# Dropping the unused key transposes at the end of each sequence and reordering the early and boundary steps on TensorE and ScalarE

A Trainium2 kernel in raw Bass, reviewed for correctness before it was run.

## The reference

~~~python
import numpy as np
import jax
import jax.numpy as jnp
def _softmax(x, axis=-1):
    return jax.nn.softmax(x, axis=axis)
def _gelu(x):
    return jax.nn.gelu(x, approximate=True)
def _silu(x):
    return jax.nn.silu(x)
def _sigmoid(x):
    return jax.nn.sigmoid(x)
def _layernorm(x, axis=-1, eps=1e-05):
    m = jnp.mean(x, axis=axis, keepdims=True)
    v = jnp.var(x, axis=axis, keepdims=True)
    return (x - m) / jnp.sqrt(v + eps)
def _scatter_add(tgt, idx, src, axis=0):
    return tgt.at[idx].add(src)
def _segment_sum(src, seg, n):
    return jax.ops.segment_sum(src, seg, n)
kernel_name = 'mk_seq_postln_d1_jaxref_r4_55e439'
def setup_inputs(seed: int=0):
    np.random.seed(seed)
    _w = jnp.asarray
    def _L0_attn_setup():
        import jax, jax.numpy as jnp
        import numpy as np
        B, T, D = (1, 512, 256)
        H, S, LV = (16, 64, 12)
        HD = D // H
        NEG = -1e+30
        def _level_matrix(length, num_levels):
            t = np.arange(length)
            xor = t[:, None] ^ t[None, :]
            lv = np.zeros((length, length), dtype=np.int32)
            for k in range(num_levels - 1):
                lv += (xor >= 1 << k).astype(np.int32)
            return jnp.asarray(lv)
        def _forward(x, Wq, Wk, Wv, Wdl, Wdt, Wout, A_log, dt_bias, Lp, ln_g, ln_b):
            Bb, Tt, Dd = x.shape
            Q = (x @ Wq.T).reshape(Bb, Tt, H, S)
            K = (x @ Wk.T).reshape(Bb, Tt, H, S)
            V = (x @ Wv.T).reshape(Bb, Tt, H, HD)
            dl = (x @ Wdl.T).reshape(Bb, Tt, H, LV)
            A = -jnp.exp(A_log)
            dt = jax.nn.softplus(x @ Wdt.T + dt_bias)
            g = A[None, None, :] * dt
            Lam = jax.nn.softplus(Lp[None, None] * dl)
            cg = jnp.cumsum(g, axis=1)
            diff = cg[:, :, None, :] - cg[:, None, :, :]
            tri = np.tril(np.ones((Tt, Tt), dtype=bool))
            decay = jnp.exp(jnp.where(tri[None, :, :, None], diff, NEG))
            levels = _level_matrix(Tt, LV)
            lam_ts = jnp.take_along_axis(Lam[:, :, :, None, :], levels[None, :, None, :, None], axis=-1)[..., 0]
            scores = jnp.einsum('bthd,bshd->bhts', Q, K) * S ** (-0.5)
            Wmat = scores * jnp.transpose(decay, (0, 3, 1, 2)) * jnp.transpose(lam_ts, (0, 2, 1, 3))
            Y = jnp.einsum('bhts,bshd->bthd', Wmat, V).reshape(Bb, Tt, H * HD)
            o = Y @ Wout.T + x
            mu = o.mean(-1, keepdims=True)
            var = ((o - mu) ** 2).mean(-1, keepdims=True)
            return (o - mu) * jax.lax.rsqrt(var + 1e-05) * ln_g + ln_b
        ks = jax.random.split(jax.random.key(seed), 8)
        n = jax.random.normal
        w = 0.02
        return {'x': n(ks[0], (B, T, D), jnp.float32), 'Wq': n(ks[1], (H * S, D), jnp.float32) * w, 'Wk': n(ks[2], (H * S, D), jnp.float32) * w, 'Wv': n(ks[3], (H * HD, D), jnp.float32) * w, 'Wdl': n(ks[4], (H * LV, D), jnp.float32) * w, 'Wdt': n(ks[5], (H, D), jnp.float32) * w, 'Wout': n(ks[6], (D, H * HD), jnp.float32) * w, 'A_log': jnp.log(jnp.arange(1, H + 1, dtype=jnp.float32)), 'dt_bias': n(ks[7], (H,), jnp.float32), 'Lp': jnp.ones((H, LV), jnp.float32), 'ln_g': jnp.ones((D,), jnp.float32), 'ln_b': jnp.zeros((D,), jnp.float32)}
    _L0_attn_in = _L0_attn_setup()
    def _L0_ffn_setup():
        import jax, jax.numpy as jnp
        import numpy as np
        from jax import lax
        T, B, I, M, O = (64, 64, 256, 256, 256)
        def _xavier(key, shape):
            fan_out, fan_in = shape
            limit = float(np.sqrt(6.0 / (fan_in + fan_out)))
            return jax.random.uniform(key, shape, jnp.float32, -limit, limit)
        key = jax.random.key(seed)
        ks = jax.random.split(key, 9)
        x = jax.random.normal(ks[0], (T, B, I), jnp.float32)
        return {'x': x, 'wf': _xavier(ks[1], (M, I)), 'uf': _xavier(ks[2], (M, M)), 'bf': jnp.zeros((M,), jnp.float32), 'wi': _xavier(ks[3], (M, I)), 'ui': _xavier(ks[4], (M, M)), 'bi': jnp.zeros((M,), jnp.float32), 'wc': _xavier(ks[5], (M, I)), 'uc': _xavier(ks[6], (M, M)), 'bc': jnp.zeros((M,), jnp.float32), 'wo': _xavier(ks[7], (O, I)), 'uo': _xavier(ks[8], (O, M)), 'bo': jnp.zeros((O,), jnp.float32), 'in_c': jnp.zeros((M,), jnp.float32)}
    _L0_ffn_in = _L0_ffn_setup()
    _d = {'L0_attn_x': _L0_attn_in['x'], 'L0_attn_Wq': _L0_attn_in['Wq'], 'L0_attn_Wk': _L0_attn_in['Wk'], 'L0_attn_Wv': _L0_attn_in['Wv'], 'L0_attn_Wdl': _L0_attn_in['Wdl'], 'L0_attn_Wdt': _L0_attn_in['Wdt'], 'L0_attn_Wout': _L0_attn_in['Wout'], 'L0_attn_A_log': _L0_attn_in['A_log'], 'L0_attn_dt_bias': _L0_attn_in['dt_bias'], 'L0_attn_Lp': _L0_attn_in['Lp'], 'L0_attn_ln_g': _L0_attn_in['ln_g'], 'L0_attn_ln_b': _L0_attn_in['ln_b'], 'L0_ffn_wf': _L0_ffn_in['wf'], 'L0_ffn_uf': _L0_ffn_in['uf'], 'L0_ffn_bf': _L0_ffn_in['bf'], 'L0_ffn_wi': _L0_ffn_in['wi'], 'L0_ffn_ui': _L0_ffn_in['ui'], 'L0_ffn_bi': _L0_ffn_in['bi'], 'L0_ffn_wc': _L0_ffn_in['wc'], 'L0_ffn_uc': _L0_ffn_in['uc'], 'L0_ffn_bc': _L0_ffn_in['bc'], 'L0_ffn_wo': _L0_ffn_in['wo'], 'L0_ffn_uo': _L0_ffn_in['uo'], 'L0_ffn_bo': _L0_ffn_in['bo'], 'L0_ffn_in_c': _L0_ffn_in['in_c']}
    _x0 = _d['L0_attn_x']
    _d['L0_attn_x'] = jax.random.normal(jax.random.fold_in(jax.random.key(seed), 1), (2, 2048, 256), dtype=_x0.dtype)
    del _x0
    return _d
def reference(L0_attn_x, L0_attn_Wq, L0_attn_Wk, L0_attn_Wv, L0_attn_Wdl, L0_attn_Wdt, L0_attn_Wout, L0_attn_A_log, L0_attn_dt_bias, L0_attn_Lp, L0_attn_ln_g, L0_attn_ln_b, L0_ffn_wf, L0_ffn_uf, L0_ffn_bf, L0_ffn_wi, L0_ffn_ui, L0_ffn_bi, L0_ffn_wc, L0_ffn_uc, L0_ffn_bc, L0_ffn_wo, L0_ffn_uo, L0_ffn_bo, L0_ffn_in_c):
    def _L0_attn_ref(x, Wq, Wk, Wv, Wdl, Wdt, Wout, A_log, dt_bias, Lp, ln_g, ln_b):
        import jax, jax.numpy as jnp
        import numpy as np
        B, T, D = (1, 512, 256)
        H, S, LV = (16, 64, 12)
        HD = D // H
        NEG = -1e+30
        def _level_matrix(length, num_levels):
            t = np.arange(length)
            xor = t[:, None] ^ t[None, :]
            lv = np.zeros((length, length), dtype=np.int32)
            for k in range(num_levels - 1):
                lv += (xor >= 1 << k).astype(np.int32)
            return jnp.asarray(lv)
        def _forward(x, Wq, Wk, Wv, Wdl, Wdt, Wout, A_log, dt_bias, Lp, ln_g, ln_b):
            Bb, Tt, Dd = x.shape
            Q = (x @ Wq.T).reshape(Bb, Tt, H, S)
            K = (x @ Wk.T).reshape(Bb, Tt, H, S)
            V = (x @ Wv.T).reshape(Bb, Tt, H, HD)
            dl = (x @ Wdl.T).reshape(Bb, Tt, H, LV)
            A = -jnp.exp(A_log)
            dt = jax.nn.softplus(x @ Wdt.T + dt_bias)
            g = A[None, None, :] * dt
            Lam = jax.nn.softplus(Lp[None, None] * dl)
            cg = jnp.cumsum(g, axis=1)
            diff = cg[:, :, None, :] - cg[:, None, :, :]
            tri = np.tril(np.ones((Tt, Tt), dtype=bool))
            decay = jnp.exp(jnp.where(tri[None, :, :, None], diff, NEG))
            levels = _level_matrix(Tt, LV)
            lam_ts = jnp.take_along_axis(Lam[:, :, :, None, :], levels[None, :, None, :, None], axis=-1)[..., 0]
            scores = jnp.einsum('bthd,bshd->bhts', Q, K) * S ** (-0.5)
            Wmat = scores * jnp.transpose(decay, (0, 3, 1, 2)) * jnp.transpose(lam_ts, (0, 2, 1, 3))
            Y = jnp.einsum('bhts,bshd->bthd', Wmat, V).reshape(Bb, Tt, H * HD)
            o = Y @ Wout.T + x
            mu = o.mean(-1, keepdims=True)
            var = ((o - mu) ** 2).mean(-1, keepdims=True)
            return (o - mu) * jax.lax.rsqrt(var + 1e-05) * ln_g + ln_b
        return _forward(x, Wq, Wk, Wv, Wdl, Wdt, Wout, A_log, dt_bias, Lp, ln_g, ln_b)
    def _L0_ffn_ref(x, wf, uf, bf, wi, ui, bi, wc, uc, bc, wo, uo, bo, in_c):
        import jax, jax.numpy as jnp
        import numpy as np
        from jax import lax
        T, B, I, M, O = (64, 64, 256, 256, 256)
        def _xavier(key, shape):
            fan_out, fan_in = shape
            limit = float(np.sqrt(6.0 / (fan_in + fan_out)))
            return jax.random.uniform(key, shape, jnp.float32, -limit, limit)
        batch = x.shape[1]
        c0 = jnp.broadcast_to(in_c, (batch, in_c.shape[0]))
        def step(c, xt):
            ft = jax.nn.sigmoid(xt @ wf.T + c @ uf.T + bf)
            it = jax.nn.sigmoid(xt @ wi.T + c @ ui.T + bi)
            gt = jnp.tanh(xt @ wc.T + c @ uc.T + bc)
            c = ft * c + it * gt
            return (c, None)
        c_final, _ = lax.scan(step, c0, x)
        h = jnp.tanh(jnp.einsum('tbi,oi->tbo', x, wo) + c_final @ uo.T + bo)
        return h
    x = L0_attn_x
    x = _layernorm(x + _L0_attn_ref(x, L0_attn_Wq, L0_attn_Wk, L0_attn_Wv, L0_attn_Wdl, L0_attn_Wdt, L0_attn_Wout, L0_attn_A_log, L0_attn_dt_bias, L0_attn_Lp, L0_attn_ln_g, L0_attn_ln_b), axis=-1)
    x = _layernorm(x + _L0_ffn_ref(x, L0_ffn_wf, L0_ffn_uf, L0_ffn_bf, L0_ffn_wi, L0_ffn_ui, L0_ffn_bi, L0_ffn_wc, L0_ffn_uc, L0_ffn_bc, L0_ffn_wo, L0_ffn_uo, L0_ffn_bo, L0_ffn_in_c), axis=-1)
    return x
_drawn_inputs = setup_inputs
def setup_inputs(seed=0):
    import zlib
    import numpy as np
    out = dict(_drawn_inputs(seed))
    spreads = {'L0_attn_Lp': (1.0, 0.2),
     'L0_attn_ln_g': (1.0, 0.2),
     'L0_attn_ln_b': (0.0, 0.1),
     'L0_ffn_bf': (0.0, 0.1),
     'L0_ffn_bi': (0.0, 0.1),
     'L0_ffn_bc': (0.0, 0.1),
     'L0_ffn_bo': (0.0, 0.1),
     'L0_ffn_in_c': (0.0, 0.1)}
    factors = {}
    for name, (base, spread) in spreads.items():
        noise = np.random.default_rng([zlib.crc32(name.encode()), seed]).standard_normal(out[name].shape)
        drawn = base * np.exp(spread * noise) if base else spread * noise
        out[name] = jnp.asarray(drawn.astype(out[name].dtype))
    for name, factor in factors.items():
        out[name] = (out[name] * factor).astype(out[name].dtype)
    return out
~~~

## The kernel before

This version passed the check below.

Parts that the change does not touch are left out, as marked.

~~~python
import numpy as np
import concourse.bass as bass
from concourse import mybir
from contextlib import ExitStack
P = 128
F32 = mybir.dt.float32
F32R = mybir.dt.float32r
ALU = mybir.AluOpType
ACT = mybir.ActivationFunctionType
AX = mybir.AxisListType
H = 16
LV = 12
NL = LV + 1
NT = 4096
NC = NT // P
CB = 16
NSG = NC // 2
NG = 4 * NC
NEG = -1.0e30
LN2_64 = 64.0 * float(np.log(2.0))
TINY = 2.0 ** -64
EPS = 1e-5
C_TRI, C_ONE, C_ID = 0, 128, 256
C_M8, C_EPS, C_HALF, C_AT, C_CT = 384, 416, 417, 418, 930
C_END = 1442
B_LP, B_BI, B_AL, B_G, B_B, B_BO = 0, 208, 416, 432, 688, 944
B_END = 1200
WF, WI, WC, UF, UI, UC, WO, UO = range(8)
def bc(ap, axis, n):
    shape = list(ap.shape)
    shape.insert(axis, n)
    return ap.unsqueeze(axis).broadcast_to(shape)
STEPS = range(-3, NG + 13)
FIRST_FFN = NG - 1
def token_jobs(s):
    out = []
    for d, j in ((12, 7), (0, 0), (0, 1), (1, 2), (3, 8), (5, 3), (7, 4), (8, 5)):
        n = s + 11 - d
        if n % 8 == 0 and (0 if j == 7 else 1) <= n // 8 < NSG:
            out.append((n // 8, j))
    return out
def project_jobs(s):
    sg, j = (s + 9) // 8, (s + 9) % 8
    return [(sg, j)] if 1 <= sg < NSG else []
def project_bank(j):
    return 1 if j % 4 == 0 else 0
def chunk_at(s, d):
    return (s - d) // 4 if s >= d and (s - d) % 4 == 0 and (s - d) // 4 < NC else None
def split_x_at(s):
    return (s + 13) // 8 if s % 8 == 3 and 2 <= (s + 13) // 8 < NSG else None
def misc_jobs(s):
    out = []
    if 0 <= s < NG:
        ci, cc = s // 4, (s // 4) % CB
        if s % 4 == 0:
            out += [("keys", ci, 0), ("keys", ci, 1)]
        if s % 4 == 1 and cc:
            out += [("inter", ci, 0), ("inter", ci, 1)]
        if s % 4 == 3 and cc < CB - 1:
            out += [("state", ci, 0)]
    for sg, j in token_jobs(s):
        if j == 3:
            out += [("cgt", sg, 0)]
        if j == 5:
            out += [("cft", sg, 0)]
    for sg, j in token_jobs(s):
        if j == 0:
            out += [("tok", sg, 0), ("tok", sg, 1)]
    return out
MISC = {}
for _s in range(-4, NG):
    for _job in misc_jobs(_s) if _s > -4 else [("tok", 0, 0), ("tok", 0, 1), ("cgt", 0, 0), ("cft", 0, 0)]:
        MISC[_job] = (len(MISC) % 2, len(MISC) // 2)
INTER = {ci: n for n, ci in enumerate([c for c in range(NC) if c % CB])}
STATE = {ci: n for n, ci in enumerate([c for c in range(NC) if c % CB < CB - 1])}
MERGE = {ci: n for n, ci in enumerate([c for c in STATE if c % 4 == 3])}
def runs(cc):
    out = []
    for l in [l for l in range(4) if cc >> l & 1]:
        if out and out[-1][0] + out[-1][2] == l:
            out[-1][2] += 1
        else:
            out.append([l, bin(cc & (1 << l) - 1).count("1"), 1])
    return out
def ffn_groups():
    def g0(blk, mt):
        return [("x", blk, 0, mt, n) for n in range(3)]
    def g1(blk):
        return [u for n in range(3) for u in (("x", blk, 1, 1, n), ("c", blk, 1, n))]
    out = [[("t", 0, 0), ("t", 0, 1)], g0(0, 0), g0(0, 1)]
    for blk in range(4):
        x, c = [[(k, blk) + ((1,) if k == "x" else ()) + (0, n) for n in range(3)] for k in "xc"]
        if blk == 0:
            out += [x, c]
        else:
            out += [x[0:2] + [("o", 4 * blk - 2)] + x[2:3] + c[0:1] + [("o", 4 * blk - 1)] + c[1:3]]
        if blk < 3:
            g, a = g1(blk), g0(blk + 1, 1)
            out += [[("t", blk + 1, 0)], g[0:4] + [("t", blk + 1, 1)] + g[4:6], g0(blk + 1, 0)]
            out += [[("o", 4 * blk)] + a[0:2] + [("o", 4 * blk + 1)] + a[2:3]]
    return out + [[("h", h, n) for h in range(2) for n in range(3)], [("o", n) for n in range(12, 18)]]
GROUPS = ffn_groups()
UNITS = [u for g in GROUPS for u in g]
TURN = {u[1:]: n for n, u in enumerate([u for u in UNITS if u[0] == "t"])}
YUSE = {u: n for n, u in enumerate([u for u in UNITS if u[0] == "t" or (u[0] == "o" and u[1] < 16)])}
LAST = {12: (3, 6), 13: (4, 5), 14: (7, 0), 15: (1, 2)}
def units_at(s):
    n = s - FIRST_FFN
    return [] if n < 0 else [u for g in (GROUPS[n:] if s == STEPS[-1] else GROUPS[n:n + 1]) for u in g]
def program(nc, x, xT, wqk, wtok, wout, wffn, cst, bcv, fv, out):
    ctx = ExitStack()
    with ctx:
        scr = nc.dram_tensor("scr", (8, 8, 2, 128), F32, kind="Internal").ap()
        def sb(name, shape, dt=F32):
            return ctx.enter_context(nc.sbuf_tensor(name, shape, dt))
        def sem(name):
            return ctx.enter_context(nc.semaphore(name))
        banks = [ctx.enter_context(nc.psum_tensor(f"bank{i}", [P, 512], F32)) for i in range(8)]
        XP, YB, MB = banks[1:5], banks[5], banks[6:8]
        xs = sb("xs", [P, NC, 256])
        wH, wL = [sb(n, [P, 2, 2048], F32R) for n in ("wH", "wL")]
        wtH, wtL = [sb(n, [P, 2, 464], F32R) for n in ("wtH", "wtL")]
        xt = [sb(f"xt{i}", [P, 2, 256]) for i in range(2)]
        wo = sb("wo", [P, 2, 256])
        cs = sb("cs", [P, C_CT])
        bv = sb("bv", [P, B_END])
        fvs = sb("fvs", [P, 8])
        yt = sb("yt", [P, 256])
        oo = sb("oo", [P, 256])
        x1 = sb("x1", [P, 256])
        st1 = sb("st1", [P, 6])
        mv1 = sb("mv1", [P, 2])
        lr1 = sb("lr1", [P, 1])
        rs1 = sb("rs1", [P, 1])
        st2 = sb("st2", [P, 6])
        mv2 = sb("mv2", [P, 2])
        lr2 = sb("lr2", [P, 1])
        rs2 = sb("rs2", [P, 1])
        b0 = sb("b0", [P, 2, 3])
        c0H, c0L = [sb(n, [P, 2, 2], F32R) for n in ("c0H", "c0L")]
        mv3 = sb("mv3", [P, NC, 2])
        rs3 = sb("rs3", [P, NC])
        lr3 = sb("lr3", [P, NC])
        nm3 = sb("nm3", [P, NC])
        nb3 = sb("nb3", [P, NC])
        first = ExitStack()
        def sb1(name, shape, dt=F32):
            return first.enter_context(nc.sbuf_tensor(name, shape, dt))
# ... lines 149 to 162 left out
        C = sb1("C", [P, H, 32])
        CT = [sb1(f"CT{i}", [P, 512]) for i in range(2)]
        AT = [sb1(f"AT{i}", [P, 4, 128]) for i in range(2)]
        QT = [QT0, sb1("QT1", [P, 8, 256])]
        KT = [KT0, sb1("KT1", [P, 8, 256])]
# ... lines 168 to 170 left out
        S = sb1("S", [P, 4, 4, 48])
        E = sb1("E", [P, H, 128])
        Vw = [sb1(f"Vw{i}", [P, 2, 256]) for i in range(2)]
        V = [sb1(f"V{i}", [P, 2, 384]) for i in range(3)]
        W = sb1("W", [P, H, 128])
# ... lines 176 to 187 left out
        def turned(blk, k):
            return banks[4 + k] if blk or not k else banks[6]
        wt0 = W[:, :, :].rearrange("p h t -> p (h t)")[:, 0:928].rearrange("p (k n) -> p k n", k=2)
        w0 = [t[:, :, :].rearrange("p m t -> p (m t)") for t in (QT[1], KT[1])]
# ... lines 192 to 225 left out
        def wcol(n, mt=None):
            return slice(256 * n + 128 * mt, 256 * n + 128 * mt + 128) if mt is not None else slice(256 * n, 256 * n + 256)
        block = ctx.enter_context(nc.Block())
        @block.sync
# ... lines 230 to 294 left out
        def _(e):
# ... lines 296 to 299 left out
            def mm3(o, aH, aL, bH, bL, start, stop):
                mm(o, aH, bH, start, False)
                mm(o, aH, bL, False, False)
                return mm(o, aL, bH, False, stop)
            def exponents(ci):
                b = ci % 2
                e.wait_ge(d_ct, ci + 1)
# ... lines 307 to 325 left out
            def weigh(ci, u):
# ... lines 327 to 342 left out
                y.then_inc(p_y, 1)
            def keys(ci):
                c, b = ci % 2, (ci // 2) % 2
                if c == 0:
                    e.wait_ge(a_qk, 8 * (ci // 2) + 8)
                for n in range(2):
                    m, u = MISC["keys", ci, n]
                    if u:
                        e.wait_ge(m_free[m], u)
# ... lines 352 to 354 left out
            def inter(ci):
                cc, c, b = ci % CB, ci % 2, (ci // 2) % 2
                if ci - 1 in MERGE:
                    e.wait_ge(d_S, MERGE[ci - 1] + 1)
# ... lines 359 to 361 left out
                for k in range(2):
                    m, u = MISC["inter", ci, k]
                    e.wait_ge(m_free[m], u)
                for l, i, w in runs(cc):
                    for i in range(i, i + w):
                        for o in range(2):
# ... lines 368 to 383 left out
            def state(ci):
                sg, c, b = ci // 2, ci % 2, (ci // 2) % 2
                m, u = MISC["state", ci, 0]
                e.wait_ge(m_free[m], u)
                km, ku = MISC["keys", ci, 0]
                e.wait_ge(m_free[km], ku + 1)
                km, ku = MISC["keys", ci, 1]
                e.wait_ge(m_free[km], ku + 1)
                e.wait_ge(g_vw, sg + 1)
# ... lines 393 to 399 left out
            def out_proj(ci):
# ... lines 401 to 405 left out
                t.then_inc(p_op, 1)
            def decays(sg):
                m, u = MISC["cgt", sg, 0]
                e.wait_ge(d_gg, sg + 1)
# ... lines 410 to 452 left out
            def project(sg, j):
# ... lines 454 to 456 left out
                if sg == 1:
                    if j < 4:
                        e.wait_ge(d_wl, 3 + 2 * (j % 2))
                    else:
                        e.wait_ge(g_wl, 2 + 2 * (j % 2))
                if not project_bank(j):
                    e.wait_ge(a_qk, 8 * sg + (j - 1 if j % 4 == 1 else j))
                elif sg > 1 or j:
# ... lines 465 to 482 left out
            def turn_block(blk, t):
                e.wait_ge(d_x2, 16 * t + 4 * blk + 4)
                if blk == 0 and t == 0:
                    e.wait_ge(d_w, 4 * NC)
                for k in range(2):
                    use = YUSE["t", blk, t]
                    if use:
                        e.wait_ge(d_y[k], use)
                    elif k == 1:
                        e.wait_ge(m_free[0], len([m for m, u in MISC.values() if m == 0]))
                    if blk == 1 and t == 0 and k == 1:
                        e.wait_ge(d_oo, NC)
                    for q in range(4):
                        y = tr(turned(blk, k)[:, 128 * q:128 * q + 128], xs[:, 16 * t + 4 * blk + q, 128 * k:128 * k + 128])
                    y.then_inc(p_turn, 1)
            def gate_x(blk, t, mt, n):
                y, idx = blk % 2, 4 * blk + 2 * t + mt
                if idx >= 2:
                    e.wait_ge(a_g, 3 * (idx - 2) + n + 1)
                elif n == 0:
                    e.wait_ge(d_b0, 1)
                if n == 0:
                    e.wait_ge(d_y[1], YUSE["t", blk, t] + 1)
                if idx == 1 and n == 1:
                    e.wait_ge(d_y[1], 2)
                if idx == 1 and n == 2:
                    e.wait_ge(m_free[1], len([m for m, u in MISC.values() if m == 1]))
                for k in range(2):
                    c = wcol(WF + n, mt)
                    m = mm3(ring[mt][n][:, :], wH[:, k, c], wL[:, k, c], yH[t][y][:, k, :], yL[t][y][:, k, :],
                            k == 0, k == 1 and not t)
                if not t:
                    m.then_inc(p_gate, 1)
            def gate_c(blk, mt, n):
                y = blk % 2
                if n == 0 and mt == 0:
                    e.wait_ge(g_c1l, 2 * blk + 2)
                for k in range(2):
                    c = wcol(UF + n, mt)
                    m = mm3(ring[mt][n][:, :], wH[:, k, c], wL[:, k, c], c1H[y][:, k, :], c1L[y][:, k, :],
                            False, k == 1)
                m.then_inc(p_gate, 1)
            def gate_h(h, n):
                r = slice(256 * h, 256 * h + 256)
                e.wait_ge(a_g, 3 * (13 + h) + n + 1)
                for k in range(2):
                    c = wcol(WF + n, 1)
                    mm3(ring[1 - h][n][:, 0:256], wH[:, k, c], wL[:, k, c], yH[1][1][:, k, r], yL[1][1][:, k, r],
                        k == 0, False)
                for k in range(2):
                    c = wcol(UF + n, 1)
                    m = mm3(ring[1 - h][n][:, 0:256], wH[:, k, c], wL[:, k, c], c1H[1][:, k, r], c1L[1][:, k, r],
                            False, k == 1)
                m.then_inc(p_gate, 1)
            def outputs(n):
                blk, q = n // 4, n % 4
                y, use = blk % 2, YUSE["o", n]
                c = slice(128 * q, 128 * q + 128)
                Ba, Bb = [banks[i] for i in LAST.get(n, (4, 5))]
                if n in (12, 14, 15):
                    e.wait_ge(a_g, 48 if n == 12 else 51)
                else:
                    e.wait_ge(d_y[1], use if n < 12 else use - 1)
                for t in range(2):
                    for k in range(2):
                        m = mm3(Bb[:, 256 * t:256 * t + 256], yH[t][y][:, k, c], yL[t][y][:, k, c],
                                wH[:, k, wcol(WO)], wL[:, k, wcol(WO)], k == 0, k == 1)
                m.then_inc(p_o, 1)
                if blk < 3:
                    e.wait_ge(g_c2l, 2 * blk + 2)
                else:
                    e.wait_ge(d_c2l, 2 if n < 14 else 3)
                for k in range(2):
                    m = mm3(Ba[:, 0:256], c2H[y][:, k, c], c2L[y][:, k, c], wH[:, k, wcol(UO)], wL[:, k, wcol(UO)],
                            k == 0, k == 1)
                m.then_inc(p_o, 1)
            e.wait_ge(g_ng, 1)
            zeros = ng[:, :, :, :].rearrange("p c q h -> p (c q h)")
            for _ in range(11):
                mm(banks[0][:, 0:256], zeros[:, 0:128], zeros)
            first_tokens()
            for j in range(5):
                first_project(j)
            e.wait_ge(l_cst, 16)
            decays(0)
            for j in range(5, 8):
                first_project(j)
            turn_coefs(0)
            for s in STEPS:
                ci, n = s // 4, s % 4
                if 0 <= ci < NC and n == 0:
                    exponents(ci)
                if (c1 := chunk_at(s, 4)) is not None:
                    weigh(c1, 0)
                    weigh(c1, 1)
                if 0 <= ci < NC:
                    if n == 0:
                        keys(ci)
                    if n == 1:
                        scores(ci, 0)
                        scores(ci, 1)
                        if ci in INTER:
                            inter(ci)
                if (c1 := chunk_at(s, 6)) is not None:
                    out_proj(c1)
                for sg, j in token_jobs(s):
                    if j == 3:
                        decays(sg)
                for sg, j in project_jobs(s):
                    project(sg, j)
                if n == 3 and ci in STATE:
                    state(ci)
                for sg, j in token_jobs(s):
                    if j == 5:
                        turn_coefs(sg)
                for sg, j in token_jobs(s):
                    if j == 0:
                        tokens(sg)
                if s == FIRST_FFN - 1:
                    first_bias()
                for u in units_at(s):
                    if u[0] == "x":
                        gate_x(*u[1:])
                    elif u[0] == "c":
                        gate_c(*u[1:])
                    elif u[0] == "h":
                        gate_h(*u[1:])
                    elif u[0] == "t":
                        turn_block(*u[1:])
                    elif u[1] < 16:
                        outputs(u[1])
        @block.scalar
        def _(e):
            def act(o, i, f, **kw):
                return e.activation(o, i, f, **kw)
            def split_x(sg):
                i = sg % 2
                e.wait_ge(l_xt[sg % 2], xt_landed(sg))
                if sg >= 3:
                    e.wait_ge(p_proj, 8 * (sg - 2) + 8)
                act(xH[i][:, :, :], xt[sg % 2][:, :, :], ACT.Copy).then_inc(a_xh, 1)
            def split_wq(i):
                e.wait_ge(l_wq[i], 32)
                c = slice(512 * i, 512 * i + 512)
                for k in range(2):
                    act(wH[:, k, c], w0[k][:, c], ACT.Copy).then_inc(a_wh, 1)
            def project(sg, j):
                n = 5 * (j % 2) if sg == 0 else project_bank(j)
                b, q = sg % 2, j % 2 == 0
                m0 = j if q else 8 + j - 1
                src = banks[n][:, :].rearrange("p (m t) -> p m t", m=2)
                e.wait_ge(p_proj, 8 * sg + j + 1)
                if sg == 1 and j == 0:
                    e.wait_ge(d_wl, 5)
                    e.wait_ge(g_wl, 4)
                if sg >= 2 and j == 0:
                    e.wait_ge(p_sc, 4 * (sg - 2) + 4)
                if q:
                    act(QT[b][:, m0:m0 + 2, :], src, ACT.Copy, scale=0.125).then_inc(a_qk, 1)
                else:
                    act(KT[b][:, m0 - 8:m0 - 6, :], src, ACT.Copy).then_inc(a_qk, 1)
            def tokens(sg, j):
                b = sg % 2
                if j == 0:
                    for c in range(2):
                        m, u = MISC["tok", sg, c]
                        e.wait_ge(d_pre, 2 * sg + c + 1)
                        if sg < 3 and c == 0:
                            e.wait_ge(g_v0, sg + 1)
                        if sg >= 3 and c == 0:
                            e.wait_ge(p_y, 4 * (sg - 3) + 4)
                        for u in range(2):
                            v = act(V[sg % 3][:, c, 192 * u:192 * u + 192].rearrange("p (n o d) -> p o n d", n=4, o=3)[:, 0:3:2],
                                    MB[m][:, 128 * u:128 * u + 128].rearrange("p (o n d) -> p o n d", o=2, n=4), ACT.Copy)
                        v.then_inc(m_free[m], 1)
                if j == 1:
                    e.wait_ge(d_abs, sg + 1)
                    act(t2[:, :, :], t1[:, :, :], ACT.Exp, scale=-1.0).then_inc(a_u, 1)
                    e.wait_ge(a_u, sg + 1)
                    act(t3[:, :, :], t2[:, :, :], ACT.Ln, bias=1.0).then_inc(a_l1, 1)
                    e.wait_ge(a_l1, sg + 1)
                    act(t4[:, :, :], t3[:, :, :], ACT.Exp, scale=-1.0).then_inc(a_lw, 1)
                if j == 8:
                    e.wait_ge(d_tm, sg + 1)
                    act(t2[:, :, :], t1[:, :, :], ACT.Ln).then_inc(a_ln, 1)
                if j == 4:
                    e.wait_ge(d_ll, sg + 1)
                    if sg >= 2:
                        m, u = MISC["state", max(c for c in STATE if c < 2 * sg - 2), 0]
                        e.wait_ge(m_free[m], u + 1)
                    if sg >= 1:
                        e.wait_ge(g_vw, sg)
                    act(dv[:, :, :], dcol[:, :, :], ACT.Exp).then_inc(a_dv, 1)
                    for e2 in range(2):
                        r = slice(64 * e2, 64 * e2 + 64)
                        act(dec[b][r, :, :], cgt[r, 32:64].rearrange("p (c e q) -> p c e q", c=2, e=2)[:, :, e2, :],
# ... lines 679 to 693 left out
            def exps(ci):
# ... lines 695 to 697 left out
                for q in range(4):
                    act(E[:, :, 32 * q:32 * q + 32], XP[q][:, :].rearrange("p (h t) -> p h t", h=H), ACT.Exp).then_inc(a_e, 1)
            def keys(ci):
                for n in range(2):
                    m, u = MISC["keys", ci, n]
                    e.wait_ge(p_kt, 2 * ci + n + 1)
                    if ci - 1 in STATE and n == 0:
                        e.wait_ge(p_st, STATE[ci - 1] + 1)
                    act(Kt[:, 512 * n:512 * n + 512], MB[m][:, :], ACT.Copy).then_inc(m_free[m], 1)
            def split_ffn(n):
# ... lines 708 to 714 left out
                    e.wait_ge(p_turn, 2 * TURN[blk, t] + k + 1)
                    if blk >= 2 and k == 0:
                        e.wait_ge(p_o, 2 * (4 * (blk - 2) + 4))
                    act(yH[t][i][:, k, :], turned(blk, k)[:, :], ACT.Copy).then_inc(a_yh, 1)
            def gate(blk, t, mt, n):
                y, idx = blk % 2, 4 * blk + 2 * t + mt
                e.wait_ge(p_gate, 3 * idx + n + 1)
                if n == 0:
                    if idx == 0:
                        e.wait_ge(d_b0, 1)
                    if blk or t:
                        p = 2 * blk + mt - (0 if t else 2)
                        if t:
                            e.wait_ge(d_c1, 2 * blk + mt + 1)
                        else:
                            e.wait_ge(d_c2, p + 1)
                            e.wait_ge(a_c2, p + 1)
                            e.wait_ge(g_c2l, p + 1)
                bias = fvs[:, 3 * mt + n:3 * mt + n + 1] if t else b0[:, mt, n:n + 1]
                act(gb[mt][n][:, :], ring[mt][n][:, :], ACT.Tanh if n == 2 else ACT.Sigmoid, bias=bias).then_inc(a_g, 1)
                if n < 2:
                    return
                if t == 0:
                    e.wait_ge(d_c1, 2 * blk + mt + 1)
                    if blk >= 2 and mt == 0:
                        e.wait_ge(p_gate, 12 * (blk - 2) + 12)
                    act(c1H[y][:, mt, :], c1[y][:, mt, :], ACT.Copy).then_inc(a_c1, 1)
                else:
                    e.wait_ge(d_c2, 2 * blk + mt + 1)
                    if blk >= 2 and mt == 0:
                        e.wait_ge(p_o, 2 * (4 * (blk - 2) + 4))
                    act(c2H[y][:, mt, :], gb[mt][1][:, :], ACT.Copy).then_inc(a_c2, 1)
            def gate_h(h, n):
                r = slice(256 * h, 256 * h + 256)
                e.wait_ge(p_gate, 45 + 3 * h + n + 1)
                if h == 0 and n == 0:
                    e.wait_ge(d_c1, 8)
                act(gb[1][n][:, r], ring[1 - h][n][:, 0:256], ACT.Tanh if n == 2 else ACT.Sigmoid,
                    bias=fvs[:, 3 + n:4 + n]).then_inc(a_g, 1)
                if n == 2:
                    e.wait_ge(d_c2, 8 + h)
                    act(c2H[1][:, 1, r], gb[1][1][:, r], ACT.Copy).then_inc(a_c2, 1)
            def outputs(n):
                i = n % 2
                e.wait_ge(d_y[1], YUSE["o", n] + 1)
                act(hh[i][:, :], hh[i][:, :], ACT.Tanh).then_inc(a_hh, 1)
            def out_norm(n):
                e.wait_ge(g_rs3, n + 1)
                act(nb3[:, n:n + 17:16], nm3[:, n:n + 17:16], ACT.Copy, scale=-1.0).then_inc(a_nb, 1)
                e.wait_ge(a_nb, n + 1)
                for c in (n, n + 16) if n < 15 else (n,):
                    a = act(xs[:, c, :], xs[:, c, :], ACT.Identity, scale=rs3[:, c:c + 1], bias=nb3[:, c:c + 1])
                a.then_inc(a_out, 1)
            e.preload_act_table_set("natural_log_exp_and_others")
            e.wait_ge(l_bv, 16)
            act(eA[:, :], bv[:, B_AL:B_AL + H], ACT.Exp).then_inc(a_ea, 1)
            e.wait_ge(d_lp, 1)
            act(wtH[:, :, :], wt0, ACT.Copy).then_inc(a_wh, 1)
            split_wq(0)
            tokens(0, 0)
            tokens(0, 1)
            project(0, 0)
            split_wq(2)
            project(0, 1)
            split_wq(1)
            project(0, 2)
            project(0, 3)
            tokens(0, 8)
            project(0, 4)
            split_x(1)
            split_wq(3)
            project(0, 5)
            tokens(0, 4)
            project(0, 6)
            project(0, 7)
            turn_coefs(0)
            for s in STEPS:
                if 0 <= s < NG and s % 4 == 0:
                    exps(s // 4)
                if s == 0:
                    tokens(1, 1)
                if (sg := split_x_at(s)) is not None:
                    split_x(sg)
                if s == NG - 4:
                    act(c0H[:, :, :], bc(c0, 2, 2), ACT.Copy).then_inc(a_c0, 1)
                if 0 <= s < NG and s % 4 == 0:
                    keys(s // 4)
                for sg, j in project_jobs(s):
                    project(sg, j)
                for sg, j in token_jobs(s):
                    if j == 5:
                        turn_coefs(sg)
                if s == -1:
                    tokens(1, 0)
                for sg, j in token_jobs(s):
                    if (sg, j) not in ((1, 0), (1, 1)):
                        tokens(sg, j)
                if 0 <= s - NG + 9 < 8:
                    split_ffn(s - NG + 9)
                for u in units_at(s):
                    if u[0] == "x" and u[2] == 0:
                        gate(*u[1:])
                    elif u[0] == "c":
                        gate(u[1], 1, *u[2:])
                    elif u[0] == "h":
                        gate_h(*u[1:])
                    elif u[0] == "t":
                        turn_block(*u[1:])
                    elif u[0] == "o":
                        if u[1] < 16:
                            outputs(u[1])
                        if 0 <= u[1] - 2 < 16:
                            out_norm(u[1] - 2)
        @block.vector
        def _(e):
            made = 0
            summed = {}
            def tt(o, a, b, op):
                return e.tensor_tensor(o, a, b, op)
            def stt(o, a, s, b, op0, op1):
                return e.scalar_tensor_tensor(out=o, in0=a, scalar=s, in1=b, op0=op0, op1=op1)
            def split_wq(i, n):
                c = slice(512 * i, 512 * i + 512)
                for k in range(2):
                    e.wait_ge(a_wh, 2 + 2 * n + k)
                    tt(wL[:, k, c], w0[k][:, c], wH[:, k, c], ALU.subtract).then_inc(d_wl, 1)
            def softplus(sg):
                nonlocal made
                e.wait_ge(a_lw, sg + 1)
                for a in (1.0, -1.0):
                    e.tensor_scalar(t1[:, :, :], (t2 if a > 0 else t1)[:, :, :], a, None, ALU.add).then_inc(d_own, 1)
                    made += 1
                    e.wait_ge(d_own, made)
                tt(t1[:, :, :], t1[:, :, :], t2[:, :, :], ALU.subtract).then_inc(d_own, 1)
                made += 1
                e.wait_ge(d_own, made)
                tt(t4[:, :, :], t4[:, :, :], t1[:, :, :], ALU.mult).then_inc(d_own, 1)
                made += 1
                e.wait_ge(d_own, made)
                tt(t3[:, :, :], t3[:, :, :], t4[:, :, :], ALU.subtract).then_inc(d_own, 1)
                made += 1
                e.wait_ge(d_own, made)
            def weights(ci, u):
                e.wait_ge(p_sc, 2 * ci + u + 1)
                e.wait_ge(a_e, 4 * ci + 4)
                if ci:
                    e.wait_ge(p_y, 2 * ci + u - 1)
                for k in range(2):
                    hs = slice(8 * k + 4 * u, 8 * k + 4 * u + 4)
                    tt(W[:, hs, :], XP[2 * u + k][:, :].rearrange("p (h t) -> p h t", h=4), E[:, hs, :],
                       ALU.mult).then_inc(d_w, 1)
            def inter(ci):
                nonlocal made
                cc, c = ci % CB, ci % 2
                n = bin(cc).count("1")
                e.wait_ge(p_in, INTER[ci] + 1)
                e.wait_ge(l_cB[c], 128 * len([i for i in INTER if i <= ci and i % 2 == c]))
                for k in range(2):
                    m, u = MISC["inter", ci, k]
                    for l, i, w in runs(cc):
                        src = MB[m][:, 128 * i:128 * i + 128 * w].rearrange("p (l t) -> p l t", l=w)
                        if n == 1:
                            o = zs[ci % 2][:, 128 * k:128 * k + 128].unsqueeze(1)
                        else:
                            o = zt[:, i:i + w, 128 * k:128 * k + 128]
                        z = tt(o, src, cB[c][:, l:l + w, k, :], ALU.mult)
                    z.then_inc(m_free[m], 1)
                for k in range(2):
                    m, u = MISC["inter", ci, k]
                    e.wait_ge(m_free[m], u + 1)
                if n == 4:
                    tt(zt[:, 0:2, :], zt[:, 0:2, :], zt[:, 2:4, :], ALU.add).then_inc(d_own, 1)
                if n == 3:
                    tt(zt[:, 0, :], zt[:, 0, :], zt[:, 2, :], ALU.add).then_inc(d_own, 1)
                if n > 2:
# ... lines 890 to 904 left out
            def state(ci):
                nonlocal made
                cc, sg, c, b = ci % CB, ci // 2, ci % 2, (ci // 2) % 2
                nb, z = cc.bit_length(), ((cc + 1) & -(cc + 1)).bit_length() - 1
                def part(l):
                    return S[:, l, :, :].rearrange("p n (o d) -> p o n d", o=3)[:, 0:3:2]
# ... lines 911 to 916 left out
                if nb:
# ... lines 918 to 922 left out
                    e.wait_ge(d_own, made)
                e.wait_ge(p_st, STATE[ci] + 1)
                src = MB[m][:, 0:128].rearrange("p (o n d) -> p o n d", o=2, n=4)
                if z == 0:
# ... lines 927 to 929 left out
                for l in range(1, z):
# ... lines 931 to 933 left out
                    tt(S[:, z, :, :], S[:, z, :, :], S[:, l, :, :], ALU.add).then_inc(d_S if last else d_own, 1)
                    if not last:
                        made += 1
                        e.wait_ge(d_own, made)
# ... lines 938 to 1093 left out
            def out_stats(n):
                nonlocal made
                i = n % 2
                if n not in (13, 15):
                    e.wait_ge(g_hh, min(n + 1, 14))
                else:
# ... lines 1100 to 1128 left out
            for s in STEPS:
                if (ci := chunk_at(s, 5)) is not None:
                    turn_y(ci)
                if 0 <= s < NG and s % 4 in (1, 2):
                    weights(s // 4, s % 4 - 1)
                for sg, j in token_jobs(s - 1):
                    if j in (5, 7):
                        turn_levels(2 * sg + (j - 5) // 2)
                if (ci := chunk_at(s, 6)) is not None:
                    out_proj(ci)
                if s == FIRST_FFN:
                    first_bias()
                for u in units_at(s):
# ... lines 1142 to 1149 left out
                    elif u[0] == "o":
# ... lines 1151 to 1154 left out
                        if u[1] == 17:
                            last_norm()
                if 0 <= s < NG and s % 4 == 1 and s // 4 in INTER:
                    inter(s // 4)
                if 0 <= s < NG and s % 4 == 3 and s // 4 in STATE:
                    state(s // 4)
                for sg, j in token_jobs(s):
                    tokens(sg, j)
                if (ci := chunk_at(s, 8)) is not None:
                    normalise(ci)
                if (ci := chunk_at(s, 9)) is not None:
                    outer_stats(ci)
                if (ci := chunk_at(s, 11)) is not None:
                    outer_norm(ci)
        @block.gpsimd
        def _(e):
# ... lines 1171 to 1195 left out
            def decayed_values(sg):
# ... lines 1197 to 1202 left out
                if sg >= 2:
                    e.wait_ge(p_st, STATE[max(c for c in STATE if c < 2 * sg - 2)] + 1)
                for c in range(2):
                    for u in range(2):
# ... lines 1207 to 1262 left out
            for s in STEPS:
                if s == NG - 4:
                    e.wait_ge(a_c0, 1)
                    tt(c0L[:, :, :], bc(c0, 2, 2), c0H[:, :, :], ALU.subtract).then_inc(g_c0, 1)
                for u in units_at(s):
# ... lines 1268 to 1271 left out
                    elif u[0] == "o":
                        if u[1] < 16 and u[1] not in (13, 15):
                            outputs(u[1])
                        if 0 <= u[1] - 1 < 16:
# ... lines 1276 to 1281 left out
                            tt(nm3[:, r], mv3[:, r, 0], rs3[:, r], ALU.mult).then_inc(g_rs3, 1)
                if (sg := split_x_at(s)) is not None:
                    split_x(sg)
                if (ci := chunk_at(s, 7)) is not None:
                    e.wait_ge(d_mv1, ci + 1)
                    root(rs1[:, :], lr1[:, :], mv1[:, 1:2], g_rs1)
                for sg, j in token_jobs(s):
                    if j == 2 and sg > 1:
                        softplus(sg)
                    if j == 5:
                        decayed_values(sg)
                    if j in (5, 7):
                        levels(sg, (j - 5) // 2)
                if (ci := chunk_at(s, 8)) is not None:
                    e.wait_ge(d_nn, ci + 1)
                    if ci % 2 == 0:
                        e.wait_ge(l_x[ci // 2], 16)
                    tt(x1[:, :], oo[:, :], xs[:, ci, :], ALU.add).then_inc(g_x1, 1)
                if (ci := chunk_at(s, 9)) is not None:
                    e.wait_ge(d_mv2, ci + 1)
                    root(rs2[:, :], lr2[:, :], mv2[:, 1:2], g_rs2)
                if 0 <= s - NG + 9 < 8:
                    n = s - NG + 9
                    e.wait_ge(a_wf, n + 1)
                    tt(wL[:, :, wcol(n)], xt[n % 2][:, :, :], wH[:, :, wcol(n)], ALU.subtract).then_inc(g_wf, 1)
# ... lines 1307 to 1337 left out
def kernel(**a):
# ... lines 1339 to 1362 left out
    aps = [nc.dram_tensor("in_" + k, v.shape, F32, kind="ExternalInput").ap() for k, v in data.items()]
    aps.append(nc.dram_tensor("out_0", (NT, 256), F32, kind="ExternalOutput").ap())
# ... lines 1365 to 1368 left out
~~~

## The change

The last chunk of each sequence updates no carried state, so its transposed keys are never read. The change removes that chunk's key job from the MISC bank schedule, from TensorE and from ScalarE. It also issues the first exponents of the second sequence after the previous chunk's `weigh`. The first `decays(1)` on TensorE and `keys(0)` on ScalarE move behind the projections of their steps, so that the projections start sooner.

~~~diff
--- before.py
+++ after.py
@@ -51,9 +51,9 @@
 def misc_jobs(s):
     out = []
     if 0 <= s < NG:
         ci, cc = s // 4, (s // 4) % CB
-        if s % 4 == 0:
+        if s % 4 == 0 and cc < CB - 1:
             out += [("keys", ci, 0), ("keys", ci, 1)]
         if s % 4 == 1 and cc:
             out += [("inter", ci, 0), ("inter", ci, 1)]
         if s % 4 == 3 and cc < CB - 1:
@@ -569,15 +569,18 @@
                 first_project(j)
             turn_coefs(0)
             for s in STEPS:
                 ci, n = s // 4, s % 4
-                if 0 <= ci < NC and n == 0:
+                late = 0 <= ci < NC and n == 0 and ci - 1 not in STATE and ci
+                if 0 <= ci < NC and n == 0 and not late:
                     exponents(ci)
                 if (c1 := chunk_at(s, 4)) is not None:
                     weigh(c1, 0)
                     weigh(c1, 1)
+                if late:
+                    exponents(ci)
                 if 0 <= ci < NC:
-                    if n == 0:
+                    if n == 0 and ci in STATE:
                         keys(ci)
                     if n == 1:
                         scores(ci, 0)
                         scores(ci, 1)
@@ -585,12 +588,15 @@
                             inter(ci)
                 if (c1 := chunk_at(s, 6)) is not None:
                     out_proj(c1)
                 for sg, j in token_jobs(s):
-                    if j == 3:
+                    if j == 3 and sg > 1:
                         decays(sg)
                 for sg, j in project_jobs(s):
                     project(sg, j)
+                for sg, j in token_jobs(s):
+                    if j == 3 and sg == 1:
+                        decays(sg)
                 if n == 3 and ci in STATE:
                     state(ci)
                 for sg, j in token_jobs(s):
                     if j == 5:
@@ -796,12 +802,14 @@
                 if (sg := split_x_at(s)) is not None:
                     split_x(sg)
                 if s == NG - 4:
                     act(c0H[:, :, :], bc(c0, 2, 2), ACT.Copy).then_inc(a_c0, 1)
-                if 0 <= s < NG and s % 4 == 0:
+                if 0 < s < NG and s % 4 == 0 and s // 4 in STATE:
                     keys(s // 4)
                 for sg, j in project_jobs(s):
                     project(sg, j)
+                if s == 0:
+                    keys(0)
                 for sg, j in token_jobs(s):
                     if j == 5:
                         turn_coefs(sg)
                 if s == -1:
~~~

## The check

The check is the build for the chip, then a run in the instruction-level simulator with its race detector on. The run must end, and the outputs must be finite and agree with the reference within bounds. The ways it can end:

A. it passes
B. a data race: two accesses to the same memory (SBUF, PSUM or DRAM) that nothing orders, a PSUM bank conflict among them
C. a semaphore race: a wait that different increments can meet, or an increment or clear that is not ordered with a wait and can change what the wait sees
D. deadlock or hang: instructions wait on each other for ever, whether the build finds the cycle, the simulator stops, or the run times out
E. NaN or inf turns up in an output or on the way
F. wrong values: finite, but they differ from the reference by more than the check allows
G. a read of memory that was never written or still holds another tile's data, or an access out of bounds
H. the build refuses the kernel: no space, an operand or instruction that the hardware rules do not allow, or a check of the builder such as low-precision accumulation
I. the chip stops the program with an error

## The review, before the run

**Which chunks change.** `CB = 16` and `NC = 32`, so `STATE` leaves out chunks 15 and 31. TensorE and ScalarE both skip `keys` for these two. `misc_jobs` uses the matching condition `cc < CB - 1`.

**MB banks and `m_free`.** The turns in `MISC` are rebuilt from the shorter list. Jobs are removed in pairs, so bank parity is unchanged. The waits on `u` and `u + 1`, and the totals in `turn_block` and `gate_x`, are computed from `MISC` and follow it. `state(ci)` looks up `MISC["keys", ci, n]` only for chunks in `STATE`, so the visible code raises no KeyError. The cgt job falls on s = 2 mod 8 and never shares a step with `state`. TensorE order therefore still matches `MISC` order. Safe.

**`decays(1)` after `project(1, 3)` at s = 2.** That projection needs `a_qk >= 11`, which ScalarE supplies from `project(1, 2)` at s = 1. Nothing on that path needs `decays(1)`. Safe.

**`keys(0)` after `project(1, 1)` on ScalarE.** TensorE issues `keys(0)` before `project(1, 1)`, and neither waits for the ScalarE copy of the keys. `state(0)` waits for `m_free` at s = 3. Safe.

**Late exponents.** `late` is true only for ci = 16, at s = 64. `weigh(15, u)` needs weights made by VectorE at s = 61 and 62 and the bank freed by VectorE's earlier `out_proj`. None of these depends on `exponents(16)`. Safe as far as the shown lines go.

**`Kt` and `KT` reuse.** `keys(16)` on ScalarE has no `p_st` wait, since 15 is not in `STATE`. Its `p_kt` wait comes from a TensorE instruction issued after `state(14)`. The Trainium skill's TensorE page says matmuls finish in program order, so this write-after-read is covered. `KT` is guarded by `p_sc`, which follows the key reads.

**`p_kt`, the place that deserves the least trust.** ScalarE `keys` waits with `e.wait_ge(p_kt, 2 * ci + n + 1)`. That is an absolute count which assumes two increments from every earlier chunk, and the diff leaves it alone. The increment itself is in an omitted part of TensorE `keys`. The old formula implies one per half, two per chunk.

- Chunks 0 to 14 give 30 increments, and their waits run up to 2 * 14 + 2 = 30. These match.
- Chunk 15 is now skipped and adds none.
- TensorE `keys(16)` raises the count to 31 and then 32.
- ScalarE `keys(16)` asks for 2 * 16 + 0 + 1 = 33, then 34.

Only TensorE `keys(17)`, at s = 68, could supply 33. The question is whether TensorE gets there while ScalarE is stopped at s = 64.

- At s = 64 TensorE can issue `project(9, 1)`, which needs `a_qk >= 72`, already met by group 8.
- ScalarE evacuates that projection after `keys(16)` in the same step, so it never does.
- At s = 65 TensorE reaches `project(9, 2)`. It shares bank 0 and waits for `a_qk >= 8 * 9 + 2 = 74`.
- `project(9, 0)`, at s = 63, brings `a_qk` to 73. The 74th increment is the evacuation of `project(9, 1)`, behind the blocked wait.

ScalarE waits for TensorE's `keys(17)`, and TensorE waits for ScalarE's `project(9, 1)`. A further obstacle stands behind this one. `state(16)` at s = 67 needs the `m_free` increments of ScalarE `keys(16)`. The cycle is closed. A dense rank such as `STATE[ci]` in the wait would have kept the counts equal.

**Numerics, shapes and dtypes.** No operand or formula changes. The dropped transposes feed nothing.

Chances: A 3%, B 2%, C 1%, D 91%, E 0%, F 1%, G 1%, H 1%, I 0%.

Forecast: D

## The result

The version deadlocked.

~~~text
DeadlockException: Deadlock detected!
simulate(): machine quiescent with 46 timeline(s) still parked — deadlock:
  core 0 I-10199: parked on SemWait { wait: SyncWait { sync_type: semaphore, id: 141, ant_name: Some("p_op"), wait_mode: sem_ge_imm, wait_value: Some(16), wait_reg: None }, receive_overhead_ns: 7 }
  core 0 I-10201: parked on DeviceAcquire { device: Engine { engine: DVE, component: WAIT_STAGE }, role: OTHER, parts: DeviceParts { mask: 65535, mode: 0 } }
  core 0 I-10203: parked on DeviceAcquire { device: Engine { engine: DVE, component: WAIT_STAGE }, role: OTHER, parts: DeviceParts { mask: 65535, mode: 0 } }
  core 0 I-10206: parked on DeviceAcquire { device: Engine { engine: DVE, component: WAIT_STAGE }, role: OTHER, parts: DeviceParts { mask: 65535, mode: 0 } }
  core 0 I-11973: parked on SemWait { wait: SyncWait { sync_type: semaphore, id: 150, ant_name: Some("a_xh"), wait_mode: sem_ge_imm, wait_value: Some(10), wait_reg: None }, receive_overhead_ns: 8 }
  core 0 I-284: parked on SemWait { wait: SyncWait { sync_type: semaphore, id: 214, ant_name: Some("m_free1"), wait_mode: sem_ge_imm, wait_value: Some(61), wait_reg: None }, receive_overhead_ns: 0 }
  core 0 I-3768: parked on DeviceAcquire { device: Engine { engine: PE, component: WAIT_STAGE }, role: OTHER, parts: DeviceParts { mask: 65535, mode: 0 } }
  core 0 I-3768: parked on SemWait { wait: SyncWait { sync_type: semaphore, id: 152, ant_name: Some("a_qk"), wait_mode: sem_ge_imm, wait_value: Some(74), wait_reg: None }, receive_overhead_ns: 29 }
  core 0 I-3769: parked on DeviceAcquire { device: Engine { engine: PE, component: WAIT_STAGE }, role: OTHER, parts: DeviceParts { mask: 65535, mode: 0 } }
  core 0 I-3770: parked on DeviceAcquire { device: Engine { engine: PE, component: WAIT_STAGE }, role: OTHER, parts: DeviceParts { mask: 65535, mode: 0 } }
  core 0 I-3771: parked on DeviceAcquire { device: Engine { engine: PE, component: WAIT_STAGE }, role: OTHER, parts: DeviceParts { mask: 65535, mode: 0 } }
  core 0 I-3772: parked on DeviceAcquire { device: Engine { engine: PE, component: WAIT_STAGE }, role: OTHER, parts: DeviceParts { mask: 65535, mode: 0 } }
  core 0 I-3773: parked on DeviceAcquire { device: Engine { engine: PE, component: WAIT_STAGE }, role: OTHER, parts: DeviceParts { mask: 65535, mode: 0 } }
  core 0 I-3774: parked on DeviceAcquire { device: Engine { engine: PE, component: WAIT_STAGE }, role: OTHER, parts: DeviceParts { mask: 65535, mode: 0 } }
[cut]
~~~

## The repair

A later version passed the same check. Against the failing version:

~~~diff
--- before.py
+++ after.py
@@ -700,19 +700,19 @@
             def exps(ci):
                 e.wait_ge(p_x, ci + 1)
                 if ci:
                     e.wait_ge(d_w, 4 * ci)
                 for q in range(4):
                     act(E[:, :, 32 * q:32 * q + 32], XP[q][:, :].rearrange("p (h t) -> p h t", h=H), ACT.Exp).then_inc(a_e, 1)
             def keys(ci):
                 for n in range(2):
                     m, u = MISC["keys", ci, n]
-                    e.wait_ge(p_kt, 2 * ci + n + 1)
+                    e.wait_ge(p_kt, 2 * STATE[ci] + n + 1)
                     if ci - 1 in STATE and n == 0:
                         e.wait_ge(p_st, STATE[ci - 1] + 1)
                     act(Kt[:, 512 * n:512 * n + 512], MB[m][:, :], ACT.Copy).then_inc(m_free[m], 1)
             def split_ffn(n):
                 e.wait_ge(l_xt[n % 2], wf_landed(n))
                 if n == 0:
                     e.wait_ge(p_proj, 8 * NSG)
                 act(wH[:, :, wcol(n)], xt[n % 2][:, :, :], ACT.Copy).then_inc(a_wf, 1)
             def turn_block(blk, t):
~~~

## Why

**The fault.** The change stops TensorE from running `keys` for the chunks outside `STATE` (`if n == 0 and ci in STATE:`), which are chunks 15 and 31. ScalarE skips the same two. The wait in ScalarE `keys` stayed as it was:

`e.wait_ge(p_kt, 2 * ci + n + 1)`

That value is right only if every earlier chunk raised `p_kt` twice. The raising line is in a part left out. The old wait, which passed, and the repair both imply two per executed chunk.

**The counts.** Chunks 0 to 14 give 30, and their waits end at 2 * 14 + 1 + 1 = 30. Chunk 15 now gives none. TensorE `keys(16)`, at s = 64, brings the count to 32. ScalarE `keys(16)`, at s = 64, asks first for 2 * 16 + 0 + 1 = 33. Before the change, chunk 15 supplied the missing two. Afterwards the next increment can come only from TensorE `keys(17)`, at s = 68.

**The cycle, in code order.**

- ScalarE at s = 64 runs `exps(16)`, then `keys(16)`, then `project(9, 1)`. It stops in `keys(16)`, so the evacuation of `project(9, 1)` never happens.
- TensorE at s = 64 issues `keys(16)` and `project(9, 1)`; the latter needs `a_qk >= 72`, which group 8 has met.
- TensorE at s = 65 issues the scores and reaches `project(9, 2)`. Its bank is 0, so it waits for 8 * 9 + 2 = 74.
- ScalarE `project(9, 0)`, at s = 63, made `a_qk` 73. The 74th increment is ScalarE `project(9, 1)`, behind the stopped wait.

TensorE at s = 65 therefore waits for ScalarE, and ScalarE at s = 64 waits for an increment that TensorE would make at s = 68.

**The message.** It shows the `a_qk` wait at 74, with PE instructions parked in the wait stage. Two more entries fit as consequences. The 16th `p_op` increment belongs to TensorE `out_proj(15)`, at s = 66, behind the stop. The 10th `a_xh` increment belongs to ScalarE `split_x(10)`, at s = 67, also behind its stop.

**The repair.** It has one functional line: `e.wait_ge(p_kt, 2 * STATE[ci] + n + 1)`. `STATE` numbers without gaps the chunks that run `keys`. For chunks 0 to 14 the value is unchanged. For chunk 16, `STATE[16]` is 15, so the waits are 31 and 32, exactly what TensorE `keys(16)` supplies. The last, chunk 30, asks for 2 * 29 + 2 = 60, the total of 30 chunks. This is a cure: each wait again names the increment of its own transposes.

**What has nothing to do with it.** The repair leaves alone the late `exponents(16)`, the moved `decays(1)`, the moved `keys(0)` and the shorter `MISC` list. All of them are in the version that passed.

**Not settled.** The printed part of the message is cut and does not show the `p_kt` wait, so ScalarE's stopping place comes from the counts and the one-line repair. Which engine holds the `m_free1` wait at 61 is not shown.

## On a chip

Yes: on a chip `p_kt` would likewise stop at 32 while ScalarE asks for 33, and the run would end in an execution timeout. This rests on the code's counts and on the Trainium skill's page on debugging hangs, which names an unsatisfiable set of semaphore waits as a cause of kernel hangs; no chip run is shown.

## The review in hindsight

The review found the fault. The deciding step was to treat `2 * ci + n + 1` as "an absolute count which assumes two increments from every earlier chunk" and to add up both sides past the gap: 32 supplied, 33 asked. It then checked whether TensorE could run ahead to `keys(17)`, and found `project(9, 2)` stopped on `a_qk >= 74`. The tool message shows that same value, and the repair uses the dense rank the review proposed.

## What to carry to other kernels

When a change skips some trips of a producer, look up every wait on the semaphores that producer raises, and see whether the wait value is computed from the trip number. Such a value still counts the skipped trips, so the first trip after the gap asks for more than has been supplied; where each trip that runs raises the semaphore equally often, a dense rank of those trips keeps the two sides equal. Check the first trip after the gap with real numbers, because all trips before it still match. Then ask whether the producer can run ahead far enough to make up the shortfall, or needs something that stands behind the stopped wait.
